# A change to a kernel

A Trainium2 kernel in raw Bass. Each change is traced through the code before it is run; then its result is given, and at the end why.

## The inputs

The reference program's inputs, by name, type and shape:

~~~text
x: float32 [8, 256, 256]
ctx_2048: float32 [8, 1601, 256]
mask_BxS2_bk0: bool [8, 1601]
L0_xattn_wq: float32 [256, 2048]
L0_xattn_wk: float32 [256, 512]
L0_xattn_wv: float32 [256, 512]
L0_xattn_wo: float32 [2048, 256]
L0_xattn_wk_ctx: float32 [256, 512]
L0_xattn_wv_ctx: float32 [256, 512]
L0_xattn_q_norm_w: float32 [128]
L0_xattn_k_norm_w: float32 [128]
L0_ffn_gate: float32 [8, 256]
L0_ffn_expert_bias: float32 [8]
L0_ffn_w1: float32 [8, 128, 256]
L0_ffn_w2: float32 [8, 256, 128]
L0_ffn_w3: float32 [8, 128, 256]
L0_ffn_shared_w1: float32 [128, 256]
L0_ffn_shared_w2: float32 [256, 128]
L0_ffn_shared_w3: float32 [128, 256]
L1_ffn_router_w: float32 [256, 8]
L1_ffn_gate_w: float32 [8, 256, 512]
L1_ffn_up_w: float32 [8, 256, 512]
L1_ffn_down_w: float32 [8, 512, 256]
~~~

## The kernel

This version passes the check below. Parts that the changes do not touch are left out, as marked.

~~~python
# ... lines 1 to 3 stand in the diff
F32 = mybir.dt.float32
F32R = mybir.dt.float32r
BF16 = mybir.dt.bfloat16
U32 = mybir.dt.uint32
U8 = mybir.dt.uint8
ALU = mybir.AluOpType
ACT = mybir.ActivationFunctionType
AX = mybir.AxisListType
P = 128
B, L, D = 8, 256, 256
T = 1601
NH, NKV, HD = 16, 4, 128
GRP = NH // NKV
DC = D // P
TOK = B * L
NT = TOK // P
QT = L // P
CT = -(-T // P)
TP = CT * P
KB = QT + CT
NK = KB * P
NKV_USED = QT * P + T
BG = B * NKV
NEG = -1.0e30
ROW = 1.0 / HD
E0, H0 = 8, 128
# ... lines 30 to 32 left out
def scope(ctx, nc):
    sems = []
    def sb(name, shape, dt=F32):
        return ctx.enter_context(nc.sbuf_tensor(name, shape, dt))
    def psum(name, shape, dt=F32):
        return ctx.enter_context(nc.psum_tensor(name, shape, dt))
    def sem(name):
        sems.append(ctx.enter_context(nc.semaphore(name)))
        return sems[-1]
    def clear(error, *_):
# ... lines 43 to 45 left out
        with nc.Block() as block:
            @block.gpsimd
            def _(pool):
                first = 0
# ... lines 50 to 57 left out
NORM_TILES = 4
NORM_PARTS = NT // NORM_TILES
# ... lines 60 to 64 left out
    tiles = range(part * NORM_TILES, (part + 1) * NORM_TILES)
# ... lines 66 to 70 left out
def norm_rstd(nc, pool, mean_var, rstd, half, memory, part):
    _, var_eps, _, var_ready, eps_added, rstd_ready = memory
    tiles = slice(part * NORM_TILES, (part + 1) * NORM_TILES)
    pool.wait_ge(var_ready, (part + 1) * NORM_TILES)
    nc.gpsimd.tensor_scalar(var_eps[:, tiles], mean_var[:, tiles, 1], LN_EPS, 1.0, ALU.add, ALU.mult).then_inc(eps_added, 1)
    pool.wait_ge(eps_added, part + 1)
    nc.gpsimd.tensor_tensor(rstd[:, tiles], var_eps[:, tiles], half[:, 0:NORM_TILES], ALU.pow).then_inc(rstd_ready, 1)
# ... lines 78 to 81 left out
X_TILES = NT // X_PARTS
# ... lines 83 to 85 left out
    sb, _, sem = scope(ctx, nc)
# ... lines 87 to 95 left out
        sb, psum, sem = scope(ctx, nc)
        stats = sb("stats1", [P, NT, 6])
        var_eps = sb("var_eps1", [P, NT])
        w_raw = sb("w1_raw", [P, DC, W1])
# ... lines 100 to 105 left out
        xn = sb("xn1", [P, 2, D])
        xt_hi = sb("xt1_hi", [P, 2, DC, P], F32R)
        xt_lo = sb("xt1_lo", [P, 2, DC, P], F32R)
# ... lines 109 to 129 left out
        stats_ready, var_ready, eps_added, rstd_ready = sem("stats1s"), sem("var1s"), sem("eps1s"), sem("rstd1s")
        w_hi_done, w_lo_done, w2_hi_done = sem("w1_hi_done"), [sem(f"w1_lo_done{j}") for j in range(WPIECES)], sem("w2_hi_done")
        table_ready = sem("table_ready")
        xn_ready, xt_ready = sem("xn1_ready"), sem("xt1_ready")
        xt_hi_done, xt_lo_done = sem("xt1_hi_done"), sem("xt1_lo_done")
# ... lines 135 to 204 left out
                def high(t):
                    act.wait_ge(xt_ready, t + 1)
                    if t >= 2:
                        act.wait_ge(proj_done, (t - 1) * GRAN)
                        act.wait_ge(v_done, t - 1)
                    nc.scalar.activation(xt_hi[:, t % 2, :, :], ps_x[:, 0:D].rearrange("p (c n) -> p c n", c=DC),
                                         ACT.Copy).then_inc(xt_hi_done, 1)
# ... lines 212 to 267 left out
                def normalise(t):
                    dve.wait_ge(rstd_ready, t + 1)
                    if t >= 2:
                        dve.wait_ge(xt_ready, t - 1)
                    nc.vector.tensor_scalar(xn[:, t % 2, :], x_sb[:, t, :], mean_var[:, t, 0:1], rstd[:, t:t + 1],
                                            ALU.subtract, ALU.mult).then_inc(xn_ready, 1)
                def low(t):
                    dve.wait_ge(xt_hi_done, t + 1)
                    if t >= 2:
                        dve.wait_ge(proj_done, (t - 1) * GRAN)
                        dve.wait_ge(v_done, t - 1)
                    nc.vector.tensor_tensor(xt_lo[:, t % 2, :, :], ps_x[:, 0:D].rearrange("p (c n) -> p c n", c=DC),
                                            xt_hi[:, t % 2, :, :].bitcast(F32), ALU.subtract).then_inc(xt_lo_done, 1)
# ... lines 281 to 402 left out
                def transpose_x(t):
                    pe.wait_ge(xn_ready, t + 1)
                    if t:
                        pe.wait_ge(xt_lo_done, t)
                    for c in range(DC):
                        last = nc.tensor.transpose(ps_x[:, c * P:c * P + P], xn[:, t % 2, c * P:c * P + P], ident[:, :])
                    last.then_inc(xt_ready, 1)
# ... lines 410 to 462 left out
    _, _, _, kq_loaded, v_loaded, wo_hi, wo_lo, first, (kq_hi, kq_lo, vv_hi, vv_lo) = operands[:9]
# ... lines 464 to 468 left out
        sb, psum, sem = scope(ctx, nc)
# ... lines 470 to 490 left out
        t_done, k_copied, v_copied, store_begun = sem("t2_done"), sem("k2_copied"), sem("v2_copied"), sem("store2_begun")
# ... lines 492 to 547 left out
                def high(i, p):
                    j, before = pair_place(i, p)
                    act.wait_ge(c_loaded[j], 16 * (before + 1))
                    if positive((i * 2 + p - 1) * 2):
                        act.wait_ge(v_done, (i * 2 + p - 1) * 2)
                    nc.scalar.activation(c_hi[:, j, :, :, :], c_raw[:, j, :, :].rearrange("p t (c n) -> p t c n", c=DC), ACT.Copy).then_inc(c_hi_done, 1)
# ... lines 554 to 612 left out
                def low(i, p):
                    j, _ = pair_place(i, p)
                    dve.wait_ge(c_hi_done, i * 2 + p + 1)
                    if positive((i * 2 + p - 1) * 2):
                        dve.wait_ge(v_done, (i * 2 + p - 1) * 2)
                    nc.vector.tensor_tensor(c_lo[:, j, :, :, :], c_raw[:, j, :, :].rearrange("p t (c n) -> p t c n", c=DC),
                                            c_hi[:, j, :, :, :].bitcast(F32), ALU.subtract).then_inc(c_lo_done, 1)
# ... lines 620 to 625 left out
                def normalise(i, t):
                    dve.wait_ge(rms_done, i * TB + t + 1)
                    if positive(i * TB + t - TB + 1):
                        dve.wait_ge(t_done, i * TB + t - TB + 1)
                    nc.vector.tensor_tensor(normed[:, t % TB, :].rearrange("p (h d) -> p h d", h=NKV),
                                            ps_k[:, t % TB, :].rearrange("p (h d) -> p h d", h=NKV),
                                            rms[:, t % TB, :].unsqueeze(2).to_broadcast([P, NKV, HD]), ALU.mult).then_inc(normed_done, 1)
# ... lines 633 to 755 left out
PC = 512
PB = 4
# ... lines 758 to 761 left out
OPERANDS = (("q", [P, GRP, L]), ("k", [P, NK]), ("v", [P, KB * HD]))
# ... lines 763 to 767 left out
    sb, _, sem = scope(ctx, nc)
    first = [sb(f"{name}_{part}0", shape, F32R) for name, shape in OPERANDS for part in ("hi", "lo")]
# ... lines 770 to 779 left out
    cols = slice(x * PC, min((x + 1) * PC, KB * HD))
# ... lines 781 to 796 left out
def attention(nc, q_dram, k_dram, v_dram, r_dram, x_sb, ident, ident_bf, mask_bf, ctx_operands, operands):
    _, _, _, kq_loaded, v_loaded, wo_hi, wo_lo, first, (kq_hi, kq_lo, vv_hi, vv_lo), _, q_scaled = operands
    with ExitStack() as ctx:
        sb, psum, sem = scope(ctx, nc)
        second = [sb(f"{name}_{part}1", shape, F32R) for name, shape in OPERANDS for part in ("hi", "lo")]
        q_hi, q_lo, k_hi, k_lo, v_hi, v_lo = zip(first, second)
        w2_hi, w2_lo, _, c_hi, c_lo = ctx_operands[:5]
        prob = [ctx_operands[-1]] + [sb(f"prob{n}", [P, NK]) for n in range(1, PB)]
# ... lines 805 to 811 left out
        ps_s = psum("ps_s", [P, 4, PC])
        ps_t = psum("ps_t", [P, 2, PC])
        ps_o = psum("ps_o", [P, 2, PC])
        scores_ready = sem("scores_ready")
        max_ready = sem("max_ready")
        neg_max_ready = sem("neg_max_ready")
        exp_done = sem("exp_done")
# ... lines 819 to 833 left out
        with nc.Block() as block:
# ... lines 835 to 1066 left out
            def _(pe):
# ... lines 1068 to 1114 left out
                def project(i, u):
# ... lines 1116 to 1118 left out
                    for h in range(GRP):
                        hh = bass.ds((i % 2) * (BODY_IT * GRP) + gi * GRP + h, 1)
                        a_hi, a_lo = o_hi[:, (u // 2) % 2, h, :], o_lo[:, (u // 2) % 2, h, :]
# ... lines 1122 to 1158 left out
NG = NT // GT
EXP_FLOOR = -44.0
# ... lines 1161 to 1173 stand in the diff
        bias = sb("bias4", [P, E0])
        xn = sb("xn4", [P, NT, D])
        xt = sb("xt4", [P, DC, TOK])
        score = sb("score4", [P, NT, E0])
        biased = sb("biased4", [P, NT, E0])
# ... lines 1179 to 1181 left out
        first = sb("first4", [P, NT, E0])
# ... lines 1183 to 1197 left out
        act_bf = sb("act4_bf", [P, 2, N], BF16)
        y_bf = sb("y4_bf", [P, 2, 2 * D], BF16)
# ... lines 1200 to 1211 stand in the diff
        xn_ready, xt_ready, xt_copied = sem("xn4s"), sem("xt4s"), sem("xt4_copied")
        logits, score_exps, score_dens, scored, added = sem("logits4"), sem("score_exp4s"), sem("score_den4s"), sem("scored4"), sem("biased4s")
# ... lines 1214 to 1219 left out
        h1_copied, h3_copied, exp_ready, den_ready, log_ready, inv_ready = sem("h1_4_copied"), sem("h3_4_copied"), sem("exp4s"), sem("den4s"), sem("log_den4s"), sem("inv4s")
# ... lines 1221 to 1224 left out
        with nc.Block() as block:
            @block.sync
            def _(sp):
# ... lines 1228 to 1232 left out
                for e in range(E0):
# ... lines 1234 to 1236 left out
                    sp.dma_start(w_raw[:, 2, e, :], w2_dram[e]).then_inc(w_loaded[e], 16)
                def turn(k):
# ... lines 1239 to 1241 left out
                    sp.sem_inc(turn_begun, 1)
# ... lines 1243 to 1248 stand in the diff
            def _(pool):
                for part in range(NORM_PARTS):
                    norm_rstd(nc, pool, mean_var, rstd, half, norm, part)
                for e in range(E0):
# ... lines 1253 to 1255 left out
                def scale(k):
# ... lines 1257 to 1260 left out
                    for t in range(GT):
                        tile = i * GT + t
                        nc.gpsimd.tensor_scalar(xb[:, k % XB_RING, t * D:(t + 1) * D], xn[:, tile, :], weight[:, tile, e:e + 1], 1.0,
                                                ALU.mult, ALU.mult).then_inc(xb_ready, 1)
                pool.wait_ge(xn_ready, NT)
                pool.wait_ge(weighted, 1)
                for k in range(STEPS0):
                    scale(k)
# ... lines 1269 to 1274 stand in the diff
                    act.wait_ge(xt_ready, g + 1)
                    nc.scalar.activation(xt[:, :, g * 2 * P:(g + 1) * 2 * P].rearrange("p c (t n) -> p c t n", t=2),
                                         turned[g % 4].rearrange("p (t c n) -> p c t n", t=2, c=DC), ACT.Copy).then_inc(xt_copied, 1)
# ... lines 1278 to 1284 left out
                def copy_y(k):
                    act.wait_ge(y_done, 2 * k + 1)
                    if k:
                        act.wait_ge(summed, 2 * (k - 1) + 1)
                    nc.scalar.activation(y_bf[:, 0, :], ps_y[:, 0, :], ACT.Copy).then_inc(y_copied[0], 1)
# ... lines 1290 to 1317 left out
                for k in range(STEPS0):
                    inverse(k)
                    if k + 2 < STEPS0:
                        exponential(k + 2)
                    if k >= 2:
# ... lines 1323 to 1328 stand in the diff
            def _(dve):
                def choose():
                    dve.wait_ge(score_exps, 1)
                    nc.vector.tensor_scalar(score_den[:, :, :], score_exp[:, :, :], 1.0, None, ALU.add).then_inc(score_dens, 1)
# ... lines 1333 to 1384 left out
                def copy_y(k):
                    dve.wait_ge(y_done, 2 * k + 2)
                    if k:
                        dve.wait_ge(summed, 2 * k)
                    nc.vector.tensor_copy(y_bf[:, 1, :], ps_y[:, 1, :]).then_inc(y_copied[1], 1)
# ... lines 1390 to 1412 left out
                for k in range(STEPS0):
# ... lines 1414 to 1417 left out
                    if k + 1 < STEPS0:
                        denominator(k + 1)
                    if k % E0 == 3 and k > E0:
                        dve.wait_ge(x_added, 2 * (k // E0))
# ... lines 1422 to 1431 stand in the diff
                def turn(g):
                    pe.wait_ge(xn_ready, 2 * g + 2)
# ... lines 1434 to 1496 left out
                def sums(k):
                    for h in range(2):
                        pe.wait_ge(y_copied[h], k + 1)
                        for t in range(2):
                            last = add(2 * h + t, ident_bf[:, :], y_bf[:, h, t * D:t * D + D], last=k % E0 == E0 - 1)
                        last.then_inc(summed, 1)
# ... lines 1503 to 1516 left out
                for k in range(STEPS0):
                    if k + 4 < STEPS0:
                        hidden_1(k + 4)
                    if k + 3 < STEPS0:
# ... lines 1521 to 1523 left out
                    if k % E0 == 2 and k > E0:
# ... lines 1525 to 1556 stand in the diff
        neg_max = sb("neg_max5", [P, 4])
        piece_sum = sb("piece_sum5", [P, 2, SL])
# ... lines 1559 to 1575 stand in the diff
            return not (last and n >= UB)
        def wait_low(engine, b, x):
            if b < 2:
# ... lines 1579 to 1642 stand in the diff
                    nc.gpsimd.tensor_tensor(r_lo[:, b % 2, lo:hi, :], raw_r[:, lo:hi, :], r_hi[:, b % 2, lo:hi, :].bitcast(F32),
                                            ALU.subtract).then_inc(rl_done, 1)
                def normalise(i, v):
                    tile = i * UB + v
                    pool.wait_ge(xt_ready, tile - 1)
                    nc.gpsimd.tensor_scalar(xn[:, v % 2, :], x_sb[:, tile, :], mean_var[:, tile, 0:1], rstd_scaled[:, tile:tile + 1],
# ... lines 1649 to 1659 stand in the diff
                            if not (last and u >= 2):
                                split_r(i, u // 2 + 1, x)
# ... lines 1662 to 1664 left out
                body(LAST, True)
# ... lines 1666 to 1684 stand in the diff
                            act.wait_ge(sum_ready, i * UB + n - 1)
                    nc.scalar.activation(prob[:, n % 2, lo:hi], prob[:, n % 2, lo:hi], ACT.Exp, bias=neg_max[:, n % 4:n % 4 + 1],
                                         accum_out=piece_sum[:, n % 2, p:p + 1]).then_inc(exp_done, 1)
                def high(i, u, c):
# ... lines 1689 to 1694 left out
                def high_x(i, v):
                    act.wait_ge(xt_ready, i * UB + v + 1)
                    if positive((i * UB + v - 1) * SL):
                        act.wait_ge(scores_ready, (i * UB + v - 1) * SL)
                    nc.scalar.activation(xt_hi[:, v % 2, :, :], ps_o[:, v % 2, D:2 * D].rearrange("p (c n) -> p c n", c=DC), ACT.Copy).then_inc(xt_hi_done, 1)
                def store_rows(i, u):
                    at = i * UB + u
# ... lines 1702 to 1723 stand in the diff
                            if exists(u + (s + 1) // SL, last):
                                high(i, u + (s + 1) // SL, (s + 1) % SL)
                            if exists(u + 1, last):
                                exp(i, u + 1, s)
# ... lines 1728 to 1745 left out
            def _(dve):
                def normalise(i, v):
                    tile = bass.ds(i * UB + v, 1)
                    if positive(i * UB + v - 1):
                        dve.wait_ge(xt_ready, i * UB + v - 1)
                    nc.vector.tensor_scalar(xn[:, v % 2, :], x_sb[:, tile, :].rearrange("p a n -> p (a n)"),
                                            mean_var[:, tile, 0], rstd_scaled[:, tile], ALU.subtract, ALU.mult).then_inc(xn_ready, 1)
                def low_x(i, v):
                    dve.wait_ge(xt_hi_done, i * UB + v + 1)
                    if positive((i * UB + v - 1) * SL):
                        dve.wait_ge(scores_ready, (i * UB + v - 1) * SL)
                    nc.vector.tensor_tensor(xt_lo[:, v % 2, :, :], ps_o[:, v % 2, D:2 * D].rearrange("p (c n) -> p c n", c=DC),
                                            xt_hi[:, v % 2, :, :].bitcast(F32), ALU.subtract).then_inc(xt_lo_done, 1)
                def penalty(i, b):
# ... lines 1760 to 1768 stand in the diff
                        dve.wait_ge(pt_ready, (i * UB + n - 2) * SL + p + 1)
                    dve.wait_ge(scores_ready, (i * UB + n) * SL + p + 1)
                    nc.vector.tensor_tensor_reduce(prob[:, n % 2, lo:hi], ps_s[:, p, 0:hi - lo], pen[:, (n // 2) % 2, lo:hi], 1.0, 4.0 * NEG,
                                                   ALU.add, ALU.max, piece_max[:, n % 2, p:p + 1]).then_inc(max_ready, 1)
                def negative_maximum(i, n):
                    dve.wait_ge(max_ready, (i * UB + n + 1) * SL)
# ... lines 1775 to 1785 left out
                def low(i, u, c):
# ... lines 1787 to 1791 left out
                    nc.vector.tensor_tensor(pt_lo[:, k % RINGC, 0:w], ps_t[:, k % 2, 0:w], pt_hi[:, k % RINGC, 0:w].bitcast(F32),
                                            ALU.subtract).then_inc(lo_done, 1)
                def add_x(i, u):
                    tile = bass.ds(i * UB + u, 1)
                    dve.wait_ge(inv_ready, i * UB + u + 1)
# ... lines 1797 to 1840 stand in the diff
                            if s < SL - 1 and exists(u + (s + 2) // SL, last):
                                low(i, u + (s + 2) // SL, (s + 2) % SL)
                            if exists(u + 2, last):
                                piece_maximum(i, u + 2, s)
                            if s == 0:
                                inverse_sum(i, u)
                            if s == 1:
                                if positive(i * UB + u):
                                    add_x(i, u - 1) if u else add_x(i - 1, UB - 1)
                                if u % 2 == 0 and not last:
                                    penalty(i, u // 2 + 2)
                            if s == 2 and exists(u + 3, last):
# ... lines 1853 to 1858 stand in the diff
                for i in range(1, LAST):
# ... lines 1860 to 1863 left out
            def _(pe):
                def transpose_x(i, v):
# ... lines 1866 to 1871 left out
                    if positive(i * UB + v - 1):
                        pe.wait_ge(xt_lo_done, i * UB + v - 1)
                    for c in range(DC):
# ... lines 1875 to 1897 stand in the diff
                    if positive(i * UB * SL + k - 1):
                        pe.wait_ge(lo_done, i * UB * SL + k - 1)
                    for n, blk in enumerate(blocks(c)):
                        last = nc.tensor.transpose(ps_t[:, k % 2, n * P:n * P + P], prob[:, u % 2, blk * P:blk * P + P], ident[:, :])
                    last.then_inc(pt_ready, 1)
                def products(i, u, c):
# ... lines 1904 to 1913 left out
                    out = ps_o[:, u % 2, 0:D]
                    for n, blk in enumerate(blocks(c)):
                        p_hi, p_lo = pt_hi[:, k % RINGC, n * P:n * P + P], pt_lo[:, k % RINGC, n * P:n * P + P]
                        nc.tensor.matmul(out, p_hi, r_hi[:, b, blk, :], start=blk == 0, stop=False)
# ... lines 1918 to 1926 stand in the diff
                transpose_x(0, 2)
# ... lines 1928 to 1945 left out
def route_to_slots(nc, x_sb, router_dram, weights_dram, weights, w_loaded, mean_var, rstd, half, ident, upper_bf, ones_bf, iota,
                   read_at, write_at, fact, expert_of):
    with ExitStack() as ctx:
        sb, psum, sem = scope(ctx, nc)
        norm = norm_memory(sb, sem, "norm4")
        router = sb("router6", [P, DC, E1])
        xn = sb("xn6", [P, NT, D])
# ... lines 1953 to 1964 left out
        end = sb("end6", [P, E1])
# ... lines 1966 to 1989 left out
        xn_ready, xt_ready, xt_copied, logits, scored = sem("xn6s"), sem("xt6s"), sem("xt6_copied"), sem("logits6"), sem("scored6")
# ... lines 1991 to 2148 left out
        sb, psum, sem = scope(ctx, nc)
        xg = sb("xg7", [P, RING, D])
        xn = sb("xn7", [P, 2, D])
# ... lines 2152 to 2164 left out
        xn_ready, xt_ready, xt_copied, gate_done, up_done = sem("xn7s"), sem("xt7s"), sem("xt7_copied"), sem("gate7"), sem("up7")
# ... lines 2166 to 2257 left out
                def normalise(s):
                    dve.wait_ge(gathered[s % RING], 16 * (s // RING + 1))
                    if s >= 2:
                        dve.wait_ge(xt_ready, s - 1)
                    nc.vector.tensor_scalar(xn[:, s % 2, :], xg[:, s % RING, :], fact[:, 1, s:s + 1], fact[:, 2, s:s + 1],
                                            ALU.subtract, ALU.mult).then_inc(xn_ready, 1)
# ... lines 2264 to 2288 left out
def program(nc, x_dram, ctx_dram, ctx_t_dram, mask_dram, wq, wk, wv, wo, wk_ctx, wv_ctx, q_norm_w, k_norm_w,
# ... lines 2290 to 2295 left out
    x_rows = nc.dram_tensor("x_rows_scratch", (TOK, D), F32).ap()
    with ExitStack() as ctx:
        sb, _, sem = scope(ctx, nc)
        x_sb = sb("x_sb", [P, NT, D])
        ident = sb("ident", [P, P])
        ident_bf = sb("ident_bf", [P, P], BF16)
        iota = sb("iota", [P, P])
# ... lines 2303 to 2305 left out
        half = sb("half", [P, 64])
        mean_var = sb("mean_var", [P, NT, 2])
        rstd = sb("rstd", [P, NT])
# ... lines 2309 to 2312 left out
        with ExitStack() as context_ctx:
            ctx_operands = context_operands(context_ctx, nc)
            self_projections(nc, x_sb, x_dram.rearrange("b (t p) d -> p (b t) d", p=P), ((iota, iota_dram), (upper, upper_dram), (causal, causal_dram)), consts_loaded,
                             (wq, wk, wv), rope_dram, q_norm_w, k_norm_w, q_dram, k_dram, v_dram, ctx_t_dram, (wk_ctx, wv_ctx), ctx_operands,
                             mean_var, rstd, half, half_made, ident, ident_dram, sq_sum)
            with ExitStack() as attention_ctx:
                operands = attention_operands(attention_ctx, nc)
                context_projections(nc, ctx_t_dram, k_norm_w, wo, q_dram, k_dram, v_dram, r_dram, half, ident,
                                    ((ident_bf, ident), (upper_bf, upper), (causal_bf, causal)), (consts_loaded, 48), ones_bf,
# ... lines 2322 to 2330 stand in the diff
        read_at = sb("read_at", [P, ESLOTS], U32)
# ... lines 2332 to 2360 left out
        ("ident", np.eye(P, dtype=np.float32)), ("iota", np.tile(np.arange(P, dtype=np.float32), (P, 1))),
# ... lines 2362 to 2372 left out
~~~

## The check

Each version is built for the chip and then run in the instruction-level simulator with its race detector on. The run must end, and the outputs must be finite and agree with the reference within bounds. A version can fail by a data race, a semaphore race, a deadlock, NaN or inf, wrong values, a read of memory that it has not written, or a refusal by the build. The simulator fills memory that was never written with NaN and refuses most reads of bytes that still belong to an earlier tile.

## Change 1, to the kernel above

~~~diff
--- before.py
+++ after.py
@@ -1,3 +1,4 @@
+from collections import namedtuple
 from contextlib import ExitStack
 import concourse.bass as bass
 from concourse import mybir
@@ -1161,13 +1162,62 @@
 SHARED = NG
 STEPS0 = NG * E0
 XB_RING, XBT_RING = 4, 4
-def moe_two_of_eight(nc, x_sb, norm_next, gate_dram, bias_dram, w1_dram, w3_dram, w2_dram, sw1_dram, sw3_dram, sw2_dram,
+MEM_KEYS = CT * P
+MEM_PIECES = [(0, 3), (3, 6), (6, 9), (9, CT)]
+MemoryOperands = namedtuple("MemoryOperands", [
+    "area", "keys", "mask", "pen", "rstd_scaled", "xn", "xt_hi", "xt_lo", "ps_s", "t_loaded", "r_loaded", "m_loaded", "th_done", "tl_first",
+    "pen_ready", "scaled", "xn_ready", "xt_ready", "xt_hi_done", "xt_lo_done", "scores_ready"])
+def memory_operands(ctx, nc):
+    sb, psum, sem = scope(ctx, nc)
+    return MemoryOperands(
+        area=sb("area5", [P, 2 * CT * D]), keys=sb("keys5_even", [P, 2, DC, MEM_KEYS], F32R), mask=sb("mask5", [P, 2, T], U8), pen=sb("pen5", [P, 2, T], BF16),
+        rstd_scaled=sb("rstd5", [P, NT]), xn=sb("xn5", [P, 2, D]), xt_hi=sb("xt5_hi", [P, 2, DC, P], F32R), xt_lo=sb("xt5_lo", [P, 2, DC, P], F32R),
+        ps_s=psum("ps_s5", [P, len(MEM_PIECES), 512]), t_loaded=[sem(f"t5_loaded{x}") for x in range(4)], r_loaded=[sem(f"r5_loaded{x}") for x in range(4)],
+        m_loaded=[sem(f"m5_loaded{j}") for j in range(2)], th_done=sem("t5_hi"), tl_first=sem("t5_lo_first"), pen_ready=sem("pen5s"), scaled=sem("rstd5s"),
+        xn_ready=sem("xn5s"), xt_ready=sem("xt5s"), xt_hi_done=sem("xt5_his"), xt_lo_done=sem("xt5_los"), scores_ready=sem("scores5"))
+def raw_keys(m):
+    return m.area[:, 0:CT * D].rearrange("p (t n) -> p t n", t=CT)
+def raw_rows(m):
+    return m.area[:, CT * D:2 * CT * D].rearrange("p (t n) -> p t n", t=CT)
+def piece_cols(p):
+    return MEM_PIECES[p][0] * P, min(MEM_PIECES[p][1] * P, T)
+def keys_of_piece(w, b, x):
+    return w[b % 2][:, :, MEM_PIECES[x][0] * P:MEM_PIECES[x][1] * P].rearrange("p c (t n) -> p t c n", n=P)
+def raw_of_piece(m, x):
+    return raw_keys(m)[:, MEM_PIECES[x][0]:MEM_PIECES[x][1], :].rearrange("p t (c n) -> p t c n", c=DC)
+def load_mask(sp, mask_dram, m, b, j):
+    sp.dma_start(m.mask[:, j, :], mask_dram[bass.ds(b, 1), :].to_broadcast([P, T])).then_inc(m.m_loaded[j], 16)
+def load_keys(sp, ctx_t_dram, m, b, x):
+    lo, hi = MEM_PIECES[x]
+    sp.dma_start(raw_keys(m)[:, lo:hi, :], ctx_t_dram[bass.ds(b * CT + lo, hi - lo)].rearrange("t p c n -> p t (c n)")).then_inc(m.t_loaded[x], 16)
+def load_rows(sp, ctx_dram, m, b, x):
+    lo, hi = MEM_PIECES[x]
+    sp.dma_start(raw_rows(m)[:, lo:hi, :], ctx_dram[bass.ds(b, 1), lo * P:hi * P, :].rearrange("a (t p) d -> p (a t) d", p=P)).then_inc(m.r_loaded[x], 16)
+def scale_rstd(nc, dve, rstd, rstd_ready, m, first, end):
+    dve.wait_ge(rstd_ready, end)
+    tiles = slice(first * NORM_TILES, end * NORM_TILES)
+    nc.vector.tensor_scalar(m.rstd_scaled[:, tiles], rstd[:, tiles], float(D) ** -0.5, None, ALU.mult).then_inc(m.scaled, 1)
+def make_penalty(nc, m, b):
+    nc.vector.tensor_scalar(m.pen[:, b % 2, :], m.mask[:, b % 2, :], -NEG, NEG, ALU.mult, ALU.add).then_inc(m.pen_ready, 1)
+def score_piece(nc, m, t_hi, t_lo, n, b, p):
+    lo, hi = piece_cols(p)
+    hi += (hi - lo) % 2
+    out = m.ps_s[:, p, 0:hi - lo]
+    for c in range(DC):
+        a_hi, a_lo = m.xt_hi[:, n % 2, c, :], m.xt_lo[:, n % 2, c, :]
+        k_hi, k_lo = t_hi[b % 2][:, c, lo:hi], t_lo[b % 2][:, c, lo:hi]
+        nc.tensor.matmul(out, a_hi, k_hi, start=c == 0, stop=False)
+        nc.tensor.matmul(out, a_hi, k_lo, start=False, stop=False)
+        last = nc.tensor.matmul(out, a_lo, k_hi, start=False, stop=c == DC - 1)
+    last.then_inc(m.scores_ready, 1)
+AHEAD = 3
+def moe_two_of_eight(nc, memory, ctx_t_dram, ctx_dram, mask_dram, x_sb, norm_next, gate_dram, bias_dram, w1_dram, w3_dram, w2_dram, sw1_dram, sw3_dram, sw2_dram,
                      mean_var, rstd, half, ident, ident_bf, iota):
     with ExitStack() as ctx:
         sb, psum, sem = scope(ctx, nc)
         N = GT * P
         norm = norm_memory(sb, sem, "norm2")
-        w_raw = sb("w4_raw", [P, 3, E0, D])
+        w_raw = memory.area[:, 0:3 * E0 * D].rearrange("p (n e d) -> p n e d", n=3, e=E0)
         w_bf = sb("w4_bf", [P, 3, E0, D], BF16)
         sw = sb("w4_shared", [P, 3, D])
         gate = sb("gate4", [P, DC, E0])
@@ -1200,12 +1250,12 @@
         score_exp = sb("score_exp4", [P, NT, E0])
         score_den = sb("score_den4", [P, NT, E0])
         ps_acc = psum("ps_acc4", [P, 2, 512])
-        ps_h1 = psum("ps_h1_4", [P, 2, 512])
-        ps_h3 = psum("ps_h3_4", [P, 2, 512])
+        ps_h1, ps_h3 = memory.ps_s[:, 0:2, :], memory.ps_s[:, 2:4, :]
         ps_y = psum("ps_y4", [P, 2, 512])
         pair_h1, pair_h3 = (ps_h1[:, 0, :], ps_h1[:, 1, :]), (ps_h3[:, 0, :], ps_h3[:, 1, :])
         turned = [ps_h1[:, 0, :], ps_h3[:, 0, :], ps_h3[:, 1, :], ps_y[:, 1, :]]
         ps_logits = ps_y[:, 0, 0:NT * E0]
+        first_x = [ps_h1[:, 0, v * D:(v + 1) * D].rearrange("p (c n) -> p c n", c=DC) for v in range(2)]
         w_loaded = [sem(f"w4_loaded{e}") for e in range(E0)]
         sw_loaded, gate_loaded = sem("sw4_loaded"), sem("gate4_loaded")
         w_cast = sem("w4_cast")
@@ -1243,6 +1293,20 @@
                     sp.dma_start(xbt[:, k % XBT_RING, :, :], xb[:, k % XB_RING, :], transpose=True).then_inc(xbt_loaded[k % XBT_RING], 16)
                 for k in range(STEPS0):
                     turn(k)
+                    if k == 8:
+                        sp.wait_ge(w_cast, 3 * E0)
+                    if k >= 8 and k % 2 == 0:
+                        x = k // 2 - 4
+                        if x < 4:
+                            load_keys(sp, ctx_t_dram, memory, 0, x)
+                        elif x < 6:
+                            load_mask(sp, mask_dram, memory, x - 4, x - 4)
+                        elif x < 10:
+                            load_rows(sp, ctx_dram, memory, 0, x - 6)
+                for x in range(4):
+                    sp.wait_ge(memory.th_done, x + 1)
+                    sp.wait_ge(memory.tl_first, x + 1)
+                    load_keys(sp, ctx_t_dram, memory, 1, x)
                 for j in range(XBT_RING):
                     sp.wait_ge(xbt_loaded[j], 16 * (STEPS0 // XBT_RING))
             @block.gpsimd
@@ -1269,6 +1333,13 @@
                     if k % E0 == 0 and k > E0:
                         norm_rstd(nc, pool, mean_var, rstd, half, norm_next, k // E0 - 2)
                 norm_rstd(nc, pool, mean_var, rstd, half, norm_next, NG - 2)
+                keys_hi, keys_lo = [memory.keys[:, 0]], [memory.keys[:, 1]]
+                for x in range(4):
+                    pool.wait_ge(memory.t_loaded[x], 16)
+                    nc.gpsimd.tensor_copy(keys_of_piece(keys_hi, 0, x), raw_of_piece(memory, x)).then_inc(memory.th_done, 1)
+                    pool.wait_ge(memory.th_done, x + 1)
+                    nc.gpsimd.tensor_tensor(keys_of_piece(keys_lo, 0, x), raw_of_piece(memory, x),
+                                            keys_of_piece(keys_hi, 0, x).bitcast(F32), ALU.subtract).then_inc(memory.tl_first, 1)
             @block.scalar
             def _(act):
                 for g in range(PAIRS):
@@ -1323,6 +1394,10 @@
                         copy_y(k - 2)
                     if k + 2 < STEPS0:
                         copy_h3(k + 2)
+                    if k == STEPS0 - 2:
+                        for v in range(2):
+                            act.wait_ge(memory.xt_ready, v + 1)
+                            nc.scalar.activation(memory.xt_hi[:, v, :, :], first_x[v], ACT.Copy).then_inc(memory.xt_hi_done, 1)
                 for k in (STEPS0 - 2, STEPS0 - 1):
                     copy_y(k)
             @block.vector
@@ -1422,10 +1497,24 @@
                         norm_mean_var(nc, dve, x_sb, mean_var, norm_next, k // E0 - 1)
                     if k >= 2:
                         copy_y(k - 2)
+                    if k == STEPS0 - 5:
+                        scale_rstd(nc, dve, rstd, norm_next[-1], memory, 0, 2)
+                    if k == STEPS0 - 4:
+                        dve.wait_ge(memory.scaled, 1)
+                        for v in range(2):
+                            nc.vector.tensor_scalar(memory.xn[:, v, :], x_sb[:, v, :], mean_var[:, v, 0:1], memory.rstd_scaled[:, v:v + 1],
+                                                    ALU.subtract, ALU.mult).then_inc(memory.xn_ready, 1)
+                    if k == STEPS0 - 1:
+                        for v in range(2):
+                            dve.wait_ge(memory.xt_hi_done, v + 1)
+                            nc.vector.tensor_tensor(memory.xt_lo[:, v, :, :], first_x[v], memory.xt_hi[:, v, :, :].bitcast(F32),
+                                                    ALU.subtract).then_inc(memory.xt_lo_done, 1)
                     silu(k)
                     gated(k)
-                for k in (STEPS0 - 2, STEPS0 - 1):
-                    copy_y(k)
+                copy_y(STEPS0 - 2)
+                dve.wait_ge(memory.m_loaded[0], 16)
+                make_penalty(nc, memory, 0)
+                copy_y(STEPS0 - 1)
                 add_x(NG - 1)
             @block.tensor
             def _(pe):
@@ -1525,32 +1614,39 @@
                         shared_outputs(k // E0)
                     if k >= 2:
                         sums(k - 2)
+                    if k == STEPS0 - 3:
+                        pe.wait_ge(memory.xn_ready, 2)
+                        pe.wait_ge(h1_copied, STEPS0 - 1)
+                        for v in range(2):
+                            for c in range(DC):
+                                last = nc.tensor.transpose(first_x[v][:, c, :], memory.xn[:, v, c * P:c * P + P], ident[:, :])
+                            last.then_inc(memory.xt_ready, 1)
+                def first_scores(p):
+                    pe.wait_ge(memory.xt_lo_done, 2)
+                    pe.wait_ge(memory.tl_first, p + 1)
+                    score_piece(nc, memory, [memory.keys[:, 0]], [memory.keys[:, 1]], 0, 0, p)
                 outputs(STEPS0 - 1)
-                for k in (STEPS0 - 2, STEPS0 - 1):
-                    sums(k)
-def memory_attention(nc, x_sb, norm, ctx_t_dram, ctx_dram, mask_dram, x_rows, rows_written, mean_var, rstd, half, ident):
+                sums(STEPS0 - 2)
+                first_scores(0)
+                sums(STEPS0 - 1)
+                pe.wait_ge(h1_copied, STEPS0)
+                pe.wait_ge(h3_copied, STEPS0)
+                for p in range(1, AHEAD):
+                    first_scores(p)
+def memory_attention(nc, memory, x_sb, norm, ctx_t_dram, ctx_dram, mask_dram, x_rows, rows_written, mean_var, rstd, half, ident):
     UB = 2 * QT
     NB = NT // UB
     LAST = NB - 1
-    KP = CT * P
-    SL = 4
+    SL = len(MEM_PIECES)
     RINGC = 4
-    PIECES = [(0, 3), (3, 6), (6, 9), (9, CT)]
     with ExitStack() as ctx:
         sb, psum, sem = scope(ctx, nc)
-        raw_t = sb("raw_t5", [P, CT, DC * P])
-        raw_r = sb("raw_r5", [P, CT, D])
-        mask = sb("mask5", [P, 2, T], U8)
-        pen = sb("pen5", [P, 2, T], BF16)
-        t_hi = sb("t_hi5", [P, 2, DC, KP], F32R)
-        t_lo = sb("t_lo5", [P, 2, DC, KP], F32R)
+        raw_r, pen, rstd_scaled, xn, xt_hi, xt_lo, ps_s = raw_rows(memory), memory.pen, memory.rstd_scaled, memory.xn, memory.xt_hi, memory.xt_lo, memory.ps_s
+        keys_odd = sb("keys5_odd", [P, 2, DC, MEM_KEYS], F32R)
+        t_hi, t_lo = [memory.keys[:, 0], keys_odd[:, 0]], [memory.keys[:, 1], keys_odd[:, 1]]
         r_hi = sb("r_hi5", [P, 2, CT, D], F32R)
         r_lo = sb("r_lo5", [P, 2, CT, D], F32R)
-        rstd_scaled = sb("rstd5", [P, NT])
-        xn = sb("xn5", [P, 2, D])
-        xt_hi = sb("xt5_hi", [P, 2, DC, P], F32R)
-        xt_lo = sb("xt5_lo", [P, 2, DC, P], F32R)
-        prob = sb("prob5", [P, 2, KP])
+        prob = sb("prob5", [P, 2, MEM_KEYS])
         pt_hi = sb("pt5_hi", [P, RINGC, 512], F32R)
         pt_lo = sb("pt5_lo", [P, RINGC, 512], F32R)
         piece_max = sb("piece_max5", [P, 2, SL])
@@ -1559,17 +1655,15 @@
         row_sum = sb("row_sum5", [P, 2])
         inv_row = sb("inv_row5", [P, 2])
         inv_sum = sb("inv_sum5", [P, 2])
-        ps_s = psum("ps_s5", [P, SL, 512])
         ps_t = psum("ps_t5", [P, 2, 512])
         ps_o = psum("ps_o5", [P, 2, 512])
         EARLY = NORM_PARTS - 1
-        t_loaded, r_loaded, m_loaded = [sem(f"t5_loaded{x}") for x in range(4)], [sem(f"r5_loaded{x}") for x in range(4)], [sem(f"m5_loaded{j}") for j in range(2)]
-        th_done, tl_done, rh_done, rl_done = sem("t5_hi"), sem("t5_lo"), sem("r5_hi"), sem("r5_lo")
-        tl_first, xn_pool = sem("t5_lo_first"), sem("xn5_pool")
-        mask_begun, store_begun = sem("mask5_begun"), sem("store5_begun")
-        zeroed, pen_ready, scaled = sem("zeroed5"), sem("pen5s"), sem("rstd5s")
-        xn_ready, xt_ready, xt_hi_done, xt_lo_done = sem("xn5s"), sem("xt5s"), sem("xt5_his"), sem("xt5_los")
-        scores_ready, max_ready, neg_max_ready, exp_done = sem("scores5"), sem("max5"), sem("neg_max5s"), sem("exp5")
+        t_loaded, r_loaded, m_loaded, th_done, tl_first = memory.t_loaded, memory.r_loaded, memory.m_loaded, memory.th_done, memory.tl_first
+        pen_ready, scaled, xn_ready, xt_ready, xt_hi_done, xt_lo_done = memory.pen_ready, memory.scaled, memory.xn_ready, memory.xt_ready, memory.xt_hi_done, memory.xt_lo_done
+        scores_ready = memory.scores_ready
+        tl_done, rh_done, rl_done, xn_pool = sem("t5_lo"), sem("r5_hi"), sem("r5_lo"), sem("xn5_pool")
+        mask_begun, store_begun, zeroed = sem("mask5_begun"), sem("store5_begun"), sem("zeroed5")
+        max_ready, neg_max_ready, exp_done = sem("max5"), sem("neg_max5s"), sem("exp5")
         sum_ready, recip_ready, inv_ready = sem("sum5"), sem("recip5"), sem("inv5")
         pt_ready, hi_done, lo_done, pv_done, x_added = sem("pt5"), sem("pt5_his"), sem("pt5_los"), sem("pv5"), sem("x5_added")
         def exists(n, last):
@@ -1579,64 +1673,40 @@
                 engine.wait_ge(tl_first, b * 4 + x + 1)
             else:
                 engine.wait_ge(tl_done, (b - 2) * 4 + x + 1)
-        def cols(p):
-            return PIECES[p][0] * P, min(PIECES[p][1] * P, T)
         def blocks(c):
-            return range(*PIECES[c])
-        def keys_of_piece(w, b, x):
-            return w[:, b % 2, :, PIECES[x][0] * P:PIECES[x][1] * P].rearrange("p c (t n) -> p t c n", n=P)
+            return range(*MEM_PIECES[c])
         with nc.Block() as block:
             @block.sync
             def _(sp):
-                def load_mask(b, j):
-                    sp.dma_start(mask[:, j, :], mask_dram[bass.ds(b, 1), :].to_broadcast([P, T])).then_inc(m_loaded[j], 16)
-                def load_t(b, x):
-                    lo, hi = PIECES[x]
-                    sp.dma_start(raw_t[:, lo:hi, :], ctx_t_dram[bass.ds(b * CT + lo, hi - lo)].rearrange("t p c n -> p t (c n)")).then_inc(t_loaded[x], 16)
-                def load_r(b, x):
-                    lo, hi = PIECES[x]
-                    sp.dma_start(raw_r[:, lo:hi, :], ctx_dram[bass.ds(b, 1), lo * P:hi * P, :].rearrange("a (t p) d -> p (a t) d", p=P)).then_inc(r_loaded[x], 16)
-                for x in range(4):
-                    load_t(0, x)
-                for j in range(2):
-                    load_mask(j, j)
-                for x in range(4):
-                    load_r(0, x)
-                for x in range(4):
-                    sp.wait_ge(th_done, x + 1)
-                    wait_low(sp, 0, x)
-                    load_t(1, x)
                 def both(i, more):
                     for j in range(2):
                         for x in range(4):
                             if more:
                                 sp.wait_ge(th_done, (i * 2 + j + 1) * 4 + x + 1)
                                 wait_low(sp, i * 2 + j + 1, x)
-                                load_t(i * 2 + j + 2, x)
+                                load_keys(sp, ctx_t_dram, memory, i * 2 + j + 2, x)
                             if more or j == 0:
                                 sp.wait_ge(rh_done, (i * 2 + j) * 4 + x + 1)
                                 sp.wait_ge(rl_done, (i * 2 + j) * 4 + x + 1)
-                                load_r(i * 2 + j + 1, x)
+                                load_rows(sp, ctx_dram, memory, i * 2 + j + 1, x)
                         if more:
                             sp.wait_ge(pen_ready, i * 2 + j + 1)
                             sp.sem_inc(mask_begun, 1)
-                            load_mask(i * 2 + j + 2, j)
+                            load_mask(sp, mask_dram, memory, i * 2 + j + 2, j)
                 for i in range(LAST):
                     both(i, True)
                 both(LAST, False)
             @block.gpsimd
             def _(pool):
-                nc.gpsimd.memset(prob[:, :, T:KP], 0.0).then_inc(zeroed, 1)
-                norm_rstd(nc, pool, mean_var, rstd, half, norm, EARLY)
+                nc.gpsimd.memset(prob[:, :, T:MEM_KEYS], 0.0).then_inc(zeroed, 1)
                 def split_t(i, b, x):
-                    lo, hi = PIECES[x]
                     pool.wait_ge(th_done, (i * 2 + b) * 4 + x + 1)
                     if positive((i * 2 + b - 2) * 2 * SL + 2 * SL):
                         pool.wait_ge(scores_ready, (i * 2 + b - 1) * 2 * SL)
-                    nc.gpsimd.tensor_tensor(keys_of_piece(t_lo, b, x), raw_t[:, lo:hi, :].rearrange("p t (c n) -> p t c n", c=DC),
+                    nc.gpsimd.tensor_tensor(keys_of_piece(t_lo, b, x), raw_of_piece(memory, x),
                                             keys_of_piece(t_hi, b, x).bitcast(F32), ALU.subtract).then_inc(tl_done, 1)
                 def split_r(i, b, x):
-                    lo, hi = PIECES[x]
+                    lo, hi = MEM_PIECES[x]
                     pool.wait_ge(rh_done, (i * 2 + b) * 4 + x + 1)
                     if positive((i * 2 + b - 1) * 2 * SL):
                         pool.wait_ge(pv_done, (i * 2 + b - 1) * 2 * SL)
@@ -1649,11 +1719,14 @@
                                             ALU.subtract, ALU.mult).then_inc(xn_pool, 1)
                 for x in range(4):
                     split_r(0, 0, x)
-                pool.wait_ge(scaled, 2)
                 def body(i, last):
+                    if i == 1:
+                        pool.wait_ge(scaled, 2)
                     for u in range(UB):
                         if exists(u + 4, last):
                             normalise(i, u + 4)
+                        if i == 0 and u == 2:
+                            norm_rstd(nc, pool, mean_var, rstd, half, norm, EARLY)
                         for x in (2 * (u % 2), 2 * (u % 2) + 1):
                             if not last:
                                 split_t(i, u // 2 + 2, x)
@@ -1666,19 +1739,19 @@
             @block.scalar
             def _(act):
                 def split_t(i, b, x):
-                    lo, hi = PIECES[x]
+                    lo, hi = MEM_PIECES[x]
                     act.wait_ge(t_loaded[x], (i * 2 + b + 1) * 16)
                     if positive((i * 2 + b - 1) * 2 * SL):
                         act.wait_ge(scores_ready, (i * 2 + b - 1) * 2 * SL)
-                    nc.scalar.activation(keys_of_piece(t_hi, b, x), raw_t[:, lo:hi, :].rearrange("p t (c n) -> p t c n", c=DC), ACT.Copy).then_inc(th_done, 1)
+                    nc.scalar.activation(keys_of_piece(t_hi, b, x), raw_of_piece(memory, x), ACT.Copy).then_inc(th_done, 1)
                 def split_r(i, b, x):
-                    lo, hi = PIECES[x]
+                    lo, hi = MEM_PIECES[x]
                     act.wait_ge(r_loaded[x], (i * 2 + b + 1) * 16)
                     if positive((i * 2 + b - 1) * 2 * SL):
                         act.wait_ge(pv_done, (i * 2 + b - 1) * 2 * SL)
                     nc.scalar.activation(r_hi[:, b % 2, lo:hi, :], raw_r[:, lo:hi, :], ACT.Copy).then_inc(rh_done, 1)
                 def exp(i, n, p):
-                    lo, hi = cols(p)
+                    lo, hi = piece_cols(p)
                     if p == 0:
                         act.wait_ge(neg_max_ready, i * UB + n + 1)
                         if positive(i * UB + n - 1):
@@ -1702,22 +1775,21 @@
                     act.wait_ge(x_added, at + 1)
                     act.sem_inc(store_begun, 1)
                     act.dma_start(x_rows[bass.ds(at * P, P), :], x_sb[:, bass.ds(at, 1), :].rearrange("p a n -> p (a n)")).then_inc(rows_written, 16)
-                split_t(0, 0, 0)
-                high_x(0, 0)
-                split_t(0, 0, 1)
-                high_x(0, 1)
-                split_t(0, 0, 2)
-                split_t(0, 0, 3)
-                for x in range(4):
-                    split_r(0, 0, x)
+                split_r(0, 0, 0)
                 split_t(0, 1, 0)
+                split_t(0, 1, 1)
+                split_r(0, 0, 1)
                 act.wait_ge(zeroed, 1)
-                for p in range(SL):
-                    exp(0, 0, p)
-                    if p + 1 < SL:
-                        split_t(0, 1, p + 1)
+                exp(0, 0, 0)
+                exp(0, 0, 1)
+                split_t(0, 1, 2)
+                high(0, 0, 0)
+                exp(0, 0, 2)
                 high_x(0, 2)
-                high(0, 0, 0)
+                split_r(0, 0, 2)
+                exp(0, 0, 3)
+                split_t(0, 1, 3)
+                split_r(0, 0, 3)
                 def body(i, last):
                     for u in range(UB):
                         for s in range(SL):
@@ -1760,9 +1832,9 @@
                     dve.wait_ge(m_loaded[b % 2], 16 * (i + b // 2 + 1))
                     if positive((i * 2 + b - 1) * 2 * SL):
                         dve.wait_ge(max_ready, (i * 2 + b - 1) * 2 * SL)
-                    nc.vector.tensor_scalar(pen[:, b % 2, :], mask[:, b % 2, :], -NEG, NEG, ALU.mult, ALU.add).then_inc(pen_ready, 1)
+                    make_penalty(nc, memory, b)
                 def piece_maximum(i, n, p):
-                    lo, hi = cols(p)
+                    lo, hi = piece_cols(p)
                     if p == 0 and n % 2 == 0:
                         dve.wait_ge(pen_ready, i * 2 + n // 2 + 1)
                     if positive((i * UB + n - 2) * SL + p + 1):
@@ -1797,44 +1869,28 @@
                     dve.wait_ge(pv_done, (i * UB + u + 1) * SL)
                     x_t = x_sb[:, tile, :].rearrange("p a n -> p (a n)")
                     nc.vector.scalar_tensor_tensor(x_t, ps_o[:, u % 2, 0:D], inv_sum[:, u % 2:u % 2 + 1], x_t, ALU.mult, ALU.add).then_inc(x_added, 1)
-                def scale_rstd(first, end):
-                    dve.wait_ge(norm[-1], end)
-                    tiles = slice(first * NORM_TILES, end * NORM_TILES)
-                    nc.vector.tensor_scalar(rstd_scaled[:, tiles], rstd[:, tiles], float(D) ** -0.5, None, ALU.mult).then_inc(scaled, 1)
-                scale_rstd(0, EARLY)
-                dve.wait_ge(scaled, 1)
-                normalise(0, 0)
-                normalise(0, 1)
-                norm_mean_var(nc, dve, x_sb, mean_var, norm, EARLY)
                 def low_t(b, x):
-                    lo, hi = PIECES[x]
                     dve.wait_ge(th_done, b * 4 + x + 1)
-                    nc.vector.tensor_tensor(keys_of_piece(t_lo, b, x), raw_t[:, lo:hi, :].rearrange("p t (c n) -> p t c n", c=DC),
+                    nc.vector.tensor_tensor(keys_of_piece(t_lo, b, x), raw_of_piece(memory, x),
                                             keys_of_piece(t_hi, b, x).bitcast(F32), ALU.subtract).then_inc(tl_first, 1)
-                low_t(0, 0)
-                low_x(0, 0)
-                low_t(0, 1)
-                low_x(0, 1)
-                penalty(0, 0)
-                low_t(0, 2)
-                piece_maximum(0, 0, 0)
-                low_t(0, 3)
-                for p in range(1, SL):
+                for p in range(SL):
                     piece_maximum(0, 0, p)
                 negative_maximum(0, 0)
-                scale_rstd(EARLY, NORM_PARTS)
                 normalise(0, 2)
-                for p in range(SL):
-                    piece_maximum(0, 1, p)
+                low_t(1, 0)
+                piece_maximum(0, 1, 0)
+                piece_maximum(0, 1, 1)
+                low_t(1, 1)
+                low(0, 0, 0)
+                piece_maximum(0, 1, 2)
+                low_x(0, 2)
+                piece_maximum(0, 1, 3)
                 negative_maximum(0, 1)
-                low_t(1, 0)
+                low(0, 0, 1)
+                low_t(1, 2)
                 penalty(0, 1)
-                low_x(0, 2)
                 normalise(0, 3)
-                for x in range(1, SL):
-                    low_t(1, x)
-                low(0, 0, 0)
-                low(0, 0, 1)
+                low_t(1, 3)
                 def body(i, last):
                     for u in range(UB):
                         for s in range(SL):
@@ -1853,6 +1909,10 @@
                                 low_x(i, u + 3)
                         if exists(u + 2, last):
                             negative_maximum(i, u + 2)
+                        if i == 0 and u == 1:
+                            norm_mean_var(nc, dve, x_sb, mean_var, norm, EARLY)
+                        if i == 0 and u == 3:
+                            scale_rstd(nc, dve, rstd, norm[-1], memory, 2, NORM_PARTS)
                         if exists(u + 1, last):
                             low(i, u + 1, 1)
                 body(0, False)
@@ -1875,23 +1935,14 @@
                         last = nc.tensor.transpose(ps_o[:, v % 2, D + c * P:D + c * P + P], xn[:, v % 2, c * P:c * P + P], ident[:, :])
                     last.then_inc(xt_ready, 1)
                 def scores(i, n, p):
-                    b = (n // 2) % 2
-                    lo, hi = cols(p)
-                    hi += (hi - lo) % 2
+                    b = n // 2
                     if p == 0:
                         pe.wait_ge(xt_lo_done, i * UB + n + 1)
                     if n % 2 == 0:
                         wait_low(pe, i * 2 + n // 2, p)
                     if positive((i * UB + n - 1) * SL + p + 1):
                         pe.wait_ge(max_ready, (i * UB + n - 1) * SL + p + 1)
-                    out = ps_s[:, p, 0:hi - lo]
-                    for c in range(DC):
-                        a_hi, a_lo = xt_hi[:, n % 2, c, :], xt_lo[:, n % 2, c, :]
-                        k_hi, k_lo = t_hi[:, b, c, lo:hi], t_lo[:, b, c, lo:hi]
-                        nc.tensor.matmul(out, a_hi, k_hi, start=c == 0, stop=False)
-                        nc.tensor.matmul(out, a_hi, k_lo, start=False, stop=False)
-                        last = nc.tensor.matmul(out, a_lo, k_hi, start=False, stop=c == DC - 1)
-                    last.then_inc(scores_ready, 1)
+                    score_piece(nc, memory, t_hi, t_lo, n, b, p)
                 def transposes(i, u, c):
                     k = u * SL + c
                     pe.wait_ge(exp_done, (i * UB + u) * SL + c + 1)
@@ -1918,9 +1969,7 @@
                         nc.tensor.matmul(out, p_hi, r_lo[:, b, blk, :], start=False, stop=False)
                         last = nc.tensor.matmul(out, p_lo, r_hi[:, b, blk, :], start=False, stop=blk == CT - 1)
                     last.then_inc(pv_done, 1)
-                for v in range(2):
-                    transpose_x(0, v)
-                for p in range(SL):
+                for p in range(AHEAD, SL):
                     scores(0, 0, p)
                 for p in range(SL):
                     scores(0, 1, p)
@@ -2322,9 +2371,12 @@
                                     sq_sum, ctx_operands, operands)
                 attention(nc, q_dram, k_dram, v_dram, r_dram, x_sb, ident, ident_bf, causal_bf, ctx_operands, operands)
         norm_next = norm_memory(sb, sem, "norm3")
-        moe_two_of_eight(nc, x_sb, norm_next, gate, expert_bias, w1, w3, w2, sw1, sw3, sw2, mean_var, rstd, half, ident, ident_bf, iota)
         rows_written = sem("rows_written")
-        memory_attention(nc, x_sb, norm_next, ctx_t_dram, ctx_dram, mask_dram, x_rows, rows_written, mean_var, rstd, half, ident)
+        with ExitStack() as memory_ctx:
+            memory = memory_operands(memory_ctx, nc)
+            moe_two_of_eight(nc, memory, ctx_t_dram, ctx_dram, mask_dram, x_sb, norm_next, gate, expert_bias, w1, w3, w2, sw1, sw3, sw2,
+                             mean_var, rstd, half, ident, ident_bf, iota)
+            memory_attention(nc, memory, x_sb, norm_next, ctx_t_dram, ctx_dram, mask_dram, x_rows, rows_written, mean_var, rstd, half, ident)
         gate_sb = sb("gate_w", [P, E1, DC, H1])
         up_sb = sb("up_w", [P, E1, DC, H1])
         down_sb = sb("down_w", [P, E1, HC1, D])
~~~

### Trace

1. Hunks in order.
 - Header: `memory_operands` and helpers (`area`, `keys`, `mask`, `pen`, `xn`, `xt_hi`, `xt_lo`, four-bank `ps_s`, semaphores).
 - `moe_two_of_eight`: `w_raw` becomes a view of `area`; `ps_h1`, `ps_h3` become banks 0-1 and 2-3 of `ps_s`; `first_x` gives two halves of `ps_h1` bank 0.
 - MoE sync: early loads of keys, masks and rows.
 - MoE pool: splits keys of batch 0.
 - MoE ACT: `xt_hi` for v = 0, 1 at k = STEPS0-2.
 - MoE DVE: scale, normalise, `xt_lo`, penalty 0.
 - MoE PE: two tile transposes, then score pieces 0 to 2.
 - `memory_attention`: declarations, shorter prologues, last norm part moved into `body(0)`.
 - `program`: the new scope.

2. Sizes. P=128, CT=13, so `area` holds 2·13·256 = 6656 floats and `w_raw` needs 3·8·256 = 6144, which fits. PSUM in the MoE is `ps_s` 4 + `ps_acc` 2 + `ps_y` 2 = 8 banks; in attention it is `ps_s` 4 + `ps_t` 2 + `ps_o` 2 = 8. The MoE SBUF growth is tens of KiB and the whole total cannot be formed. No overflow is shown.

3. Overlay of weights by keys. Can `load_keys` hit weights not yet cast? Sync does `sp.wait_ge(w_cast, 3 * E0)` at k = 8 before any load. The increments on `w_cast` (lines 1253 to 1255) are left out; 24 fits three casts for each of eight experts. Loads go keys at k = 8, 10, 12, 14, masks at 16, 18, rows at 20 to 26. Keys fill floats 0 to 3327 and rows 3328 to 6655, so they are disjoint.

4. Key split on Pool. For each x: `t_loaded[x] >= 16`, copy to hi (`th_done`), wait `th_done >= x+1`, subtract to lo (`tl_first`). All operands are SBUF, legal for GpSimd, and the self-wait covers the core hazard. Sync then waits for `th_done` and `tl_first` of x before loading batch 1 over the raw piece. `t_loaded[x]` becomes 32, which ACT `split_t(0,1,x)` waits for as `(0+1+1)*16`. Pool's four increments of each counter come before the block ends, and ACT and DVE add the next four afterwards. Counts agree.

5. Normalisation of tiles 0 and 1. With N=512, GT=4, NG=4 and STEPS0=32. Pool makes rstd part 0 after scale(16) and part 1 after scale(24). DVE calls `scale_rstd(..., 0, 2)` at k = 27, needing `rstd_ready >= 2`, covering tiles 0 to 7. At k = 28 it waits `scaled >= 1` and writes `memory.xn`. Written before read; closed.

6. The last part moved. DVE does `norm_mean_var` of part 3 at i=0, u=1; Pool does `norm_rstd` at u=2; DVE scales tiles 8 to 15 at u=3. Pool first normalises tile 8 in `body(1)`, after `pool.wait_ge(scaled, 2)`; tiles 4 to 7 use the first scale. Could DVE at u=3 wait for Pool for ever? Pool at u=2 needs `xt_ready >= 5` for tile 6 and the part 3 statistics, both from earlier steps. No cycle is visible.

7. PE transposes at k = 29. PE waits `xn_ready >= 2` and `h1_copied >= 31`. Step 30's h1 would be in bank 0 if steps alternate over `pair_h1`, and step 31 in bank 1; the indexing is left out. On that reading bank 0 is free of h1 when the transposes start.

8. Does the reader of bank 0 stay clear of the writer? PE runs v=0, `last.then_inc(memory.xt_ready, 1)`, then at once v=1, with no wait in between. Both targets are `ps_h1[:, 0, v * D:(v + 1) * D]`: columns 0 to 255 and 256 to 511 of one 2 KiB bank, all 128 partitions. ACT does `act.wait_ge(memory.xt_ready, v + 1)`: for v=0 it waits only for 1, then reads columns 0 to 255 while PE may still be writing columns 256 to 511. Nothing orders ACT's v=0 read against PE's v=1 transposes. The Trainium skill's PSUM page states that two engines on one bank and quadrant collide even on disjoint columns, and that reads come back wrong. The bytes differ, so this is a bank conflict rather than a byte overlap.

9. Can that overlap arise in time? ACT reaches the wait after `copy_y(28)` at k = 30. PE issues the transposes at the end of k = 29, behind `sums(27)` and the `h1_copied >= 31` wait. ACT may already be waiting when the count becomes 1, and then its read starts beside the two transposes of v=1. If ACT arrives late the overlap vanishes, but no semaphore enforces it.

10. The same bank on DVE. At k = 31 DVE does `dve.wait_ge(memory.xt_hi_done, v + 1)`: with the count at 1 it reads columns 0 to 255 of bank 0 while ACT's v=1 copy may read columns 256 to 511. The same page counts read against read as a collision. The replaced prologue used `ps_o[:, v % 2, D:2 * D]`, so tiles 0 and 1 lay in different banks and this pair could not meet. The packing into one bank is new.

11. Score pieces. Piece 0 in bank 0 waits `xt_lo_done >= 2`, after both DVE reads, the second of which follows both ACT reads. Piece 1 (bank 1) and piece 2 (bank 2) follow `h1_copied >= 32` and `h3_copied >= 32`. Piece 3 is left to attention, after the block. `scores_ready` is 3 and then 4, so the `high_x(0,2)` count agrees.

12. Attention prologue. ACT: `exp(0,0,0)`, `exp(0,0,1)`, `high(0,0,0)`; DVE: `negative_maximum(0,0)`, `normalise(0,2)`, then `low(0,0,0)` before `low_x(0,2)`. `high` needs PE's transposes, which need `exp_done >= 1`; that closes. `low(0,0,0)` now precedes `low_x(0,2)`, so `products(0,0,0)` might enter `ps_o` bank 0 sooner; its own waits (lines 1904 to 1913) and the PE order (lines 1928 to 1945) are left out. `low_t(1,2)` follows `low(0,0,1)`, which needs ACT's first body step; nothing printed makes that step need `tl_first` 7.

13. Weighing. Counts, aliases and first writes close where the code is printed. The earliest fault is the sharing of `ps_h1` bank 0 by tile 0's ACT read and tile 1's PE transposes, with the ACT and DVE pair after it; it is unordered, and whether it is met depends on the detector's bank granularity. The forecast is a PSUM bank conflict, reported as a data race.

Verdict before the run: it fails with a data race (chance of passing: 42 in 100).

### Result

The version failed with a data race.

~~~text
PsumBankConflict: PSUM bank conflict (core 0): Activation READ(ps_s5) and the earlier PE WRITE(ps_s5) both use PSUM bank 0, partitions 0-31, and nothing orders them: the earlier instruction is PE instruction #16170 and engine Activation is only synchronized with PE instructions through #16168.
Prior Instruction I-45941 :  PE Matmult out=[dt.float32@ps_s5_set+384:[[2048, 128], [1, 128]]] in=[dt.float32@ident_set:[[128, 128], [1, 128]], dt.float32@xn5_set+384:[[512, 128], [1, 128]]] start_tensor_calc=True stop_tensor_calc=True is_transpose=True tile_size=(128, 128) tile_position=(0, 0)  update:S[xt5s]++1
Current Instruction I-44457 : ACT Activation wait:S[xt5s]>=1 out=[dt.float32r@xt5_hi_set:[[512, 128], [1, 256]]] in=[dt.float32@ps_s5_set:[[2048, 128], [1, 256]], 0, 1, 0] func=ActivationFunctionType.Copy  update:S[xt5_his]++1
~~~

## Trying a fix

Step 8 found this fault. `ps_s5_set+384` is v=1, c=1 (PE #16170). The Activation read waits only `S[xt5s]>=1`, which covers PE through #16168, the end of v=0. ACT needs a count of 2; step 10's DVE pair needs `xt_hi_done` of 2.

~~~diff
--- before.py
+++ after.py
@@ -1397,5 +1397,5 @@
                     if k == STEPS0 - 2:
                         for v in range(2):
-                            act.wait_ge(memory.xt_ready, v + 1)
+                            act.wait_ge(memory.xt_ready, 2)
                             nc.scalar.activation(memory.xt_hi[:, v, :, :], first_x[v], ACT.Copy).then_inc(memory.xt_hi_done, 1)
                 for k in (STEPS0 - 2, STEPS0 - 1):
@@ -1507,5 +1507,5 @@
                     if k == STEPS0 - 1:
                         for v in range(2):
-                            dve.wait_ge(memory.xt_hi_done, v + 1)
+                            dve.wait_ge(memory.xt_hi_done, 2)
                             nc.vector.tensor_tensor(memory.xt_lo[:, v, :, :], first_x[v], memory.xt_hi[:, v, :, :].bitcast(F32),
                                                     ALU.subtract).then_inc(memory.xt_lo_done, 1)
~~~

ACT now reads bank 0 after all four transposes, and DVE reads it after both ACT copies. Piece 0 already waits for `xt_lo_done` of 2. PE and ACT raise both counts without needing the waiting reader, so no cycle appears; no count or space changes. The remaining risk is a fault hidden behind the first, chiefly `ps_o` bank 0 in the attention prologue, where `low(0, 0, 0)` now precedes `low_x(0, 2)` and the waits of `products` and the PE order are left out. Chance of passing: 76 in 100.

The patched version passed the check.

The pass confirms that ordering cures the fault the message showed: the conflict itself is removed, not only the report. The patched version was not run on a chip. The DVE hunk was never tested alone, so its need is not proven by a run. The patch gives up the overlap of ACT's tile 0 copy with PE's tile 1 transposes, and DVE's with ACT. Separate banks in `first_x` would keep it, but no free bank is shown.

## Why change 1 failed

The deciding rule is in the Trainium skill's PSUM page: two engines in one bank and quadrant collide even at disjoint columns, and colliding reads mostly return wrong data. Before the change the prologue read `ps_o[:, v % 2, D:2 * D]`, so tiles 0 and 1 lay in different banks and a count per tile was enough. A run on the chip could read wrong data whenever the two accesses coincide.

The trace in hindsight. Step 8 decided it. Step 10 named a second fault, DVE against ACT in the same bank; the patched version no longer has it, though no run showed it alone. Step 9's timing doubt is settled for the checker, which objects to the missing order.

Step 7 rested on the left-out indexing of `pair_h1`, step 3 on the left-out increments of `w_cast`, and step 12 on the left-out waits of `products` and PE order. The patched version keeps all three, and its pass settles those doubts for the simulator only.

To carry over. When a change packs tiles that lay in separate PSUM banks into halves of one bank, check that every two accesses by different engines to one bank and quadrant are ordered, whichever columns they touch. A per-tile semaphore count can leave one tile's access unordered against the other tile's. The accesses may also take turns, as long as each waits for the other engine's access before it.
